# A change to a kernel

A Trainium2 kernel in raw Bass. Each change is traced through the code before it is run; then its result is given, and at the end why.

## The inputs

From the reference program:

~~~python
kernel_name = 'mk_prb_d2_jaxref_r8_40acb0'
~~~

The reference program's inputs, by name, type and shape:

~~~text
L0_attn_x: float32 [4, 512, 128]
L0_attn_W_disp: float32 [128, 256]
L0_attn_W_val: float32 [128, 128]
L0_attn_rel_pos_emb: float32 [64, 16]
L0_attn_W_strain: float32 [16, 16]
L0_attn_W_pos: float32 [16, 16]
L0_attn_W_bond: float32 [16, 1]
L0_attn_W_dmg: float32 [16, 16]
L0_attn_b_dmg: float32 [16]
L0_attn_W_dmg_out: float32 [16, 1]
L0_attn_b_dmg_out: float32 [1]
L0_attn_W_cproj: float32 [128, 128]
L0_ffn_scale: float32 [128]
L0_ffn_gate_w: float32 [16, 128]
L0_ffn_gate_b: float32 [16]
L0_ffn_mlp1_w: float32 [16, 256, 128]
L0_ffn_mlp1_b: float32 [16, 256]
L0_ffn_mlp2_w: float32 [16, 128, 128]
L0_ffn_mlp2_b: float32 [16, 128]
L1_attn_w_qkv: float32 [128, 384]
L1_attn_w_out: float32 [128, 128]
L1_ffn_rw1: float32 [128, 512]
L1_ffn_rb1: float32 [512]
L1_ffn_rw2: float32 [512, 8]
L1_ffn_rb2: float32 [8]
L1_ffn_W1: float32 [8, 128, 512]
L1_ffn_b1: float32 [8, 512]
L1_ffn_W2: float32 [8, 512, 128]
L1_ffn_b2: float32 [8, 128]
~~~

## The kernel

This version passes the check below. Parts that the changes do not touch are left out, as marked.

~~~python
from contextlib import ExitStack
import concourse.bass as bass
from concourse import mybir
F32 = mybir.dt.float32
F32R = mybir.dt.float32r
ALU = mybir.AluOpType
ACT = mybir.ActivationFunctionType
AX = mybir.AxisListType
P = 128
B, T, C = 4, 512, 128
NT = T // P
TT = B * NT
H0, BD, HS = 16, 16, 8
WIN = 64
G = 2
HG = H0 // G
PAD = WIN - 1
TP = PAD + T + 1
JQ = WIN // 4
E0, K0, I0 = 16, 4, 128
LIMIT, ALPHA = 7.0, 1.702
H1, HD = 16, 8
HQ = 4
E1, K1, FF = 8, 2, 512
FQ = FF // P
EPS = 1e-5
MASKED = -3.0e38
RING = 4
SCALE1 = float(C) ** -0.5
class Count:
    def __init__(self, sem):
        self.sem, self.n = sem, 0
    def inc(self, instruction, by=1):
        instruction.then_inc(self.sem, by)
        self.n += by
        return self.n
def chain_of(engine, count):
    def link(instruction):
        engine.wait_ge(count.sem, count.inc(instruction))
    return link
def dram_rows(tensor, offset, dims):
    return bass.AP(tensor=tensor.tensor, offset=tensor.offset + offset, ap=dims)
def build(nc, t_in, out):
    ctx = ExitStack()
    with ctx:
        def sb(name, shape, dt=F32, where=ctx):
            return where.enter_context(nc.sbuf_tensor(name, shape, dt))
        def psum(name, shape, where=ctx):
            return where.enter_context(nc.psum_tensor(name, shape, F32))
        def sem(name):
            return ctx.enter_context(nc.semaphore(name))
        ident = sb("ident", [P, P])
        ACC = sb("ACC", [P, TT, C])
# ... lines 54 to 64 left out
        last = v.max(m8[:, t, :], scores[:, t, :])
# ... lines 66 to 89 left out
def first_layer(nc, t_in, l0, sb, psum, sem, ident, ACC, nhalf, stats, mv, rstd):
# ... lines 91 to 93 left out
    tT = sb("tT", [P, B, T], F32, l0)
    w1T = sb("w1T", [P, E0, I0], F32, l0)
    w2T = sb("w2T", [P, E0, C], F32, l0)
    b1T = sb("b1T", [P, E0], F32, l0)
    route = sb("route", [P, TT, E0], F32, l0)
    wad = sb("wad", [P, G, 2, P], F32, l0)
    PT = sb("PT", [P, WIN], F32, l0)
    lred = sb("lred", [P, 2, 4, 32], F32, l0)
    mz = sb("mz", [P, JQ, WIN], F32, l0)
    bdmg = sb("bdmg", [P, 1], F32, l0)
    bdo = sb("bdo", [P, 1], F32, l0)
    wval = sb("wval", [P, C], F32, l0)
    wcp = sb("wcp", [P, G, C], F32, l0)
    lones = sb("lones", [P, 4, 32], F32, l0)
    AD = sb("AD", [P, 2, B, TP], F32, l0)
    attT = sb("attT", [P, G, 2, T], F32, l0)
    vp = sb("vp", [P, 8, HG, 32], F32, l0)
    Z = sb("Z", [P, JQ, T], F32, l0)
    d_x = [sem(f"d_x{b}") for b in range(B)]
    d_attn_w, d_gate_w, d_mlp_w, d_band0 = sem("d_attn_w"), sem("d_gate_w"), sem("d_mlp_w"), sem("d_band0")
    band = nc.dram_tensor("band", [2, 2, 32, 64, P], F32, kind="Internal").ap()
    with ExitStack() as su:
        X = sb("X", [P, TT, C], F32, su)
        XN = sb("XN", [P, TT, C], F32, su)
        TF = sb("TF", [P, TT, C], F32, su)
# ... lines 119 to 135 left out
        ones8 = sb("ones8", [P, HG], F32, su)
        mt = sb("mt", [WIN, WIN], F32, su)
        mt2 = sb("mt2", [WIN, JQ, 32, 4], F32, su)
        zero = sb("zero", [P, 2048], F32, su)
        ss = sb("ss", [P, TT], F32, su)
        r2 = sb("r2", [P, TT], F32, su)
        gsc = sb("gsc", [P, TT, E0], F32, su)
# ... lines 143 to 149 left out
        S = [psum(f"su{i}", [P, 512], su) for i in range(8)]
        block = su.enter_context(nc.Block())
# ... lines 152 to 161 left out
        def _(sp):
            for b in range(B):
                sp.dma_start(X[:, NT * b:NT * b + NT, :], x[:, NT * b:NT * b + NT, :]).then_inc(d_x[b], 16)
            wd = t_in["L0_attn_W_disp"]
            with nc.allow_non_contiguous_dma(reason="small weights"):
                sp.dma_start(wdisp[:], wd.rearrange("k (g n) -> k g n", g=G)).then_inc(d_attn_w, 16)
                for s, n in enumerate(("L0_attn_W_strain", "L0_attn_W_dmg")):
                    sp.dma_start(wrep[:, s, :], dram_rows(t_in[n], 0, [[0, HG], [BD, BD], [1, BD]])).then_inc(d_attn_w, 16)
                for s, n in enumerate(("L0_attn_W_bond", "L0_attn_W_dmg_out")):
                    sp.dma_start(wcol[:, s:s + 1], dram_rows(t_in[n], 0, [[0, HG], [1, BD], [1, 1]])).then_inc(d_attn_w, 16)
                sp.dma_start(bdmg[:], dram_rows(t_in["L0_attn_b_dmg"], 0, [[0, HG], [1, BD], [1, 1]])).then_inc(d_attn_w, 16)
                sp.dma_start(bdo[:], dram_rows(t_in["L0_attn_b_dmg_out"], 0, [[0, P], [1, 1]])).then_inc(d_attn_w, 16)
                sp.dma_start(rel[:], t_in["L0_attn_rel_pos_emb"]).then_inc(d_attn_w, 16)
                sp.dma_start(wpos[:], dram_rows(t_in["L0_attn_W_pos"], 0, [[BD, BD], [0, HG], [1, BD]])).then_inc(d_attn_w, 16)
                sp.dma_start(wval[:], t_in["L0_attn_W_val"]).then_inc(d_attn_w, 16)
                for half in range(2):
                    sp.dma_start(wcp[64 * half:64 * half + 64, :, :],
                                 t_in["L0_attn_W_cproj"].rearrange("(g r) n -> r g n", g=G)).then_inc(d_attn_w, 16)
                sp.dma_start(gw[:], t_in["L0_ffn_gate_w"]).then_inc(d_gate_w, 16)
                sp.dma_start(gb[:], dram_rows(t_in["L0_ffn_gate_b"], 0, [[0, P], [1, E0]])).then_inc(d_gate_w, 16)
                sp.dma_start(scl[:], dram_rows(t_in["L0_ffn_scale"], 0, [[1, P], [1, 1]])).then_inc(d_gate_w, 16)
                sp.dma_start(w1r[:], dram_rows(t_in["L0_ffn_mlp1_w"], 0, [[2 * C, I0], [2 * I0 * C, E0], [1, C]])).then_inc(d_mlp_w, 16)
                sp.dma_start(w2r[:], t_in["L0_ffn_mlp2_w"].rearrange("e h i -> h e i")).then_inc(d_mlp_w, 16)
                sp.dma_start(b1r[:], t_in["L0_ffn_mlp1_b"]).then_inc(d_mlp_w, 16)
                sp.dma_start(b2r[:], t_in["L0_ffn_mlp2_b"]).then_inc(d_mlp_w, 16)
            sp.wait_ge(zero_ready, 1)
            flat = band.rearrange("a k n r s -> (a k n r s)").rearrange("(p f) -> p f", p=P)
            for i in range(4):
                sp.dma_start(flat[:, 2048 * i:2048 * i + 2048], zero[:]).then_inc(d_band0, 16)
            sp.wait_ge(d_band0, 64)
        @block.gpsimd
        def _(pool):
            link = chain_of(pool, s_pool)
            link(pool.memset(ident[:], 0.0))
            pool.affine_select(out=ident[:], in_=ident[:], compare_op=ALU.not_equal, fill=1.0, base=0,
                               pattern=[[-1, P]], channel_multiplier=1).then_inc(const_ready, 1)
            pool.memset(nhalf[:], -0.5)
            link(pool.memset(ones8[:], 1.0))
            link(pool.affine_select(out=mask8[:], in_=ones8[:], compare_op=ALU.is_ge, fill=0.0, base=0,
                                    pattern=[[-BD, HG]], channel_multiplier=1))
            pool.affine_select(out=mask8[:], in_=mask8[:], compare_op=ALU.is_ge, fill=0.0, base=BD - 1,
                               pattern=[[BD, HG]], channel_multiplier=-1).then_inc(const_ready, 1)
            link(pool.memset(zero[:], 0.0))
            link(pool.affine_select(out=mt[:], in_=zero[0:WIN, 0:WIN], compare_op=ALU.is_ge, fill=MASKED,
                                    base=-PAD, pattern=[[1, WIN]], channel_multiplier=1))
            pool.tensor_copy(mt2[:], mt[:].rearrange("t (q j) -> t q j", j=4).unsqueeze(2).to_broadcast([WIN, JQ, 32, 4])
                             ).then_inc(mt_ready, 1)
            pool.memset(lones[:], 0.0)
            link(pool.memset(vp[:], 0.0))
            for hh in range(4):
                last = pool.memset(lones[:, hh, 8 * hh:8 * hh + 8], 1.0)
            link(last)
            pool.memset(AD[:, :, :, 0:PAD], 0.0)
            pool.memset(AD[:, :, :, PAD + T:TP], 0.0)
            pool.memset(xnT[:, :, 0:PAD], 0.0)
            pool.memset(xnT[:, :, PAD + T:TP], 0.0).then_inc(zero_ready, 1)
            pool.wait_ge(mv_ready, 1)
            link(pool.tensor_scalar(rstd[:], mv[:, :, 1], EPS, 1.0, ALU.add, ALU.mult))
            pool.tensor_tensor(rstd[:], rstd[:], nhalf[:], ALU.pow).then_inc(rstd_ready, 1)
            pool.wait_ge(ss_ready, 1)
            link(pool.tensor_scalar(r2[:], ss[:], 1.0 / C, EPS, ALU.mult, ALU.add))
            pool.tensor_tensor(r2[:], r2[:], nhalf[:], ALU.pow).then_inc(r2_ready, 1)
        @block.vector
        def _(v):
# ... lines 226 to 240 left out
            for s in range(2):
                for a in range(4):
                    last = v.tensor_scalar(lred[:, s, a, a:32:4], mask8[:], wcol[:, s:s + 1], None, ALU.mult)
            v.tensor_scalar(bdo[:], bdo[:], 0.5, None, ALU.mult).then_inc(blk_ready, 1)
            v.wait_ge(rstd_ready, 1)
            for t in range(TT):
                last = v.tensor_scalar(XN[:, t, :], X[:, t, :], mv[:, t, 0:1], rstd[:, t:t + 1], ALU.subtract, ALU.mult)
# ... lines 248 to 278 left out
        def _(act):
            for b in range(B):
                act.wait_ge(xnT_pe, b + 1)
                act.copy(xnT[:, b, PAD:PAD + T], S[2 + b][:, :]).then_inc(xnT_sb, 1)
            act.wait_ge(wt_pe, 1)
            act.copy(wdispT[:], S[6][:, 0:G * P]).then_inc(wt_sb, 1)
            act.wait_ge(wad_pe, 1)
            act.copy(wad[:], S[7][:]).then_inc(wad_sb, 1)
            act.wait_ge(d_gate_w, 48)
            for b in range(B):
                act.wait_ge(tT_pe, b + 1)
                act.activation(tT[:, b, :], S[2 + b][:, :], ACT.Copy, scale=scl[:, 0:1]).then_inc(tT_sb, 1)
            act.wait_ge(exp_ready, 1)
            act.activation(route[:], route[:], ACT.Exp).then_inc(exp_done, 1)
            for i in range(8):
                act.wait_ge(mlp_pe, i + 1)
                dst, e = (w1T, 4 * i) if i < 4 else (w2T, 4 * i - 16)
                act.activation(dst[:, e:e + 4, :].rearrange("p e c -> p (e c)"), S[6 + i % 2][:, :], ACT.Copy,
                               scale=1.0 if i < 4 else (LIMIT + 1.0) / 2).then_inc(mlp_sb, 1)
            for i in range(4):
                act.wait_ge(mzt_pe, i + 1)
                act.copy(mz[:, 4 * i:4 * i + 4, :].rearrange("p q t -> p (q t)"), S[4 + i % 2][:, 0:256]).then_inc(mzt_sb, 1)
# ... lines 301 to 368 left out
    items_reduced, banks_free = sem("items_reduced"), sem("banks_free")
    strain_ready, gelu_done, th_ready = sem("strain_ready"), sem("gelu_done"), sem("th_ready")
    w1_staged, h_ready, xg_ready, sig_ready, s_ready, y_ready, y_used = (
        sem(n) for n in ("w1_staged", "h_ready", "xg_ready", "sig_ready", "s_ready", "y_ready", "y_used"))
    ad_pe, ad_sb = sem("ad_pe"), sem("ad_sb")
    zm_ready, zt_ready, mx_ready, zs_ready, ex_ready = (sem(n) for n in ("zm_ready", "zt_ready", "mx_ready", "zs_ready", "ex_ready"))
    d_out = [sem("d_skew0"), sem("d_skew1")]
    d_in = [sem("d_band_in0"), sem("d_band_in1")]
    band_pe, band_act, band_dve, vw_pe, vw_sb, nd_pe, rc_ready, att_ready = (
        sem(n) for n in ("band_pe", "band_act", "band_dve", "vw_pe", "vw_sb", "nd_pe", "rc_ready", "att_ready"))
    cp_pe = sem("cp_pe")
    for g in range(G):
        with ExitStack() as lp:
            ring = sb(f"ring{g}", [P, RING, 2, B, T], F32, lp)
            xg = sb(f"xg{g}", [P, 2, T], F32, lp)
            t2 = sb(f"t2{g}", [P, 2, T], F32, lp)
            w1s = sb(f"w1s{g}", [P, I0], F32, lp)
            LG = psum(f"LG{g}", [P, 2, 2, T], lp)
            PH = psum(f"PH{g}", [P, 2, T], lp)
            PY = psum(f"PY{g}", [P, 2, 4, C], lp)
            block = lp.enter_context(nc.Block())
            N0 = g * WIN
            Q0 = g * JQ
            U0 = g * 32
            @block.gpsimd
            def _(pool):
                if g == 0:
                    pool.sem_inc(items_reduced, RING)
                    pool.sem_inc(banks_free, 2)
                    pool.sem_inc(y_used, 2)
                    pool.sem_inc(xg_ready, 1)
                def stage(it):
                    pool.tensor_copy(w1s[:], w1T[:, bass.ds(HG * g + it, 1), :]).then_inc(w1_staged, 1)
                stage(0)
                with pool.Fori(0, 7) as it:
                    pool.wait_ge(h_ready, U0 + 4 * it + 4)
                    stage(it + 1)
            @block.vector
            def _(v):
                for i in range(4):
                    v.wait_ge(ad_pe, 8 * g + 2 * i + 2)
                    v.tensor_copy(AD[:, i // 2, 2 * (i % 2) + 1, PAD:PAD + T], LG[:, i % 2, 1, :]).then_inc(ad_sb, 1)
                v.wait_ge(ad_sb, 8 * g + 8)
                def item(n, j):
                    slot = n % RING
                    v.wait_ge(items_reduced, N0 + j + 1)
                    for s, extra in ((0, PT[:, bass.ds(j, 1)]), (1, bdmg[:, 0:1])):
                        v.scalar_tensor_tensor(out=ring[:, slot, s, :, :], in0=AD[:, s, :, bass.ds(j, T)], scalar=extra,
                                               in1=AD[:, s, :, PAD:PAD + T], op0=ALU.add, op1=ALU.subtract
                                               ).then_inc(strain_ready, 1)
                def logits(par, q):
                    v.wait_ge(th_ready, Q0 + q + 1)
                    zq = Z[:, bass.ds(q, 1), :].rearrange("p o t -> p (o t)")
                    v.scalar_tensor_tensor(out=zq, in0=zq, scalar=-5.0, in1=LG[:, par, 0, :], op0=ALU.mult, op1=ALU.add
                                           ).then_inc(banks_free, 1)
                def glu_in(c, it, u):
                    v.wait_ge(h_ready, u + 1)
                    v.tensor_scalar(xg[:, c % 2, :], PH[:, c % 2, :], b1T[:, bass.ds(HG * g + it, 1)], LIMIT,
                                    ALU.add, ALU.min).then_inc(xg_ready, 1)
                def glu_out(c, u):
                    v.wait_ge(sig_ready, u + 1)
                    v.scalar_tensor_tensor(out=xg[:, c % 2, :], in0=t2[:, c % 2, :], scalar=1.0, in1=xg[:, c % 2, :],
                                           op0=ALU.add, op1=ALU.mult).then_inc(s_ready, 1)
                def combine(c, it, u):
                    v.wait_ge(y_ready, u + 1)
                    for i in range(4):
                        a = ACC[:, 4 * c + i, :]
                        ins = v.scalar_tensor_tensor(out=a, in0=PY[:, c % 2, i, :], scalar=route[:, 4 * c + i, bass.ds(HG * g + it, 1)],
                                                     in1=a, op0=ALU.mult, op1=ALU.add)
                    ins.then_inc(y_used, 1)
                def body(it, last=False):
                    j, u = 8 * it, U0 + 4 * it
                    glu_in(0, it, u)
                    item(2, j + 2)
                    glu_out(0, u)
                    item(3, j + 3)
                    glu_in(1, it, u + 1)
                    item(4, j + 4)
                    combine(0, it, u)
                    glu_out(1, u + 1)
                    item(5, j + 5)
                    logits(0, 2 * it)
                    glu_in(2, it, u + 2)
                    item(6, j + 6)
                    combine(1, it, u + 1)
                    glu_out(2, u + 2)
                    glu_in(3, it, u + 3)
                    item(7, j + 7)
                    combine(2, it, u + 2)
                    glu_out(3, u + 3)
                    if not last:
                        item(0, j + 8)
                        item(1, j + 9)
                    combine(3, it, u + 3)
                    logits(1, 2 * it + 1)
                item(0, 0)
                item(1, 1)
                with v.Fori(0, 7) as it:
                    body(it)
                body(7, True)
            @block.scalar
            def _(act):
                for i in range(4):
                    act.wait_ge(ad_pe, 8 * g + 2 * i + 1)
                    act.copy(AD[:, i // 2, 2 * (i % 2), PAD:PAD + T], LG[:, i % 2, 0, :]).then_inc(ad_sb, 1)
                def gelu(n, j):
                    slot = n % RING
                    act.wait_ge(strain_ready, 2 * (N0 + j) + 2)
                    act.activation(ring[:, slot], ring[:, slot], ACT.Gelu).then_inc(gelu_done, 1)
                def tanh(par, q):
                    act.wait_ge(items_reduced, RING + N0 + 4 * q + 4)
                    act.activation(Z[:, bass.ds(q, 1), :].rearrange("p o t -> p (o t)"), LG[:, par, 1, :], ACT.Tanh, bias=bdo[:, 0:1], scale=0.5).then_inc(th_ready, 1)
                def sig(c, u):
                    act.wait_ge(xg_ready, u + 2)
                    act.activation(t2[:, c % 2, :], xg[:, c % 2, :], ACT.Tanh, scale=ALPHA / 2).then_inc(sig_ready, 1)
                def body(it, last=False):
                    j, u = 8 * it, U0 + 4 * it
                    sig(0, u)
                    gelu(1, j + 1)
                    gelu(2, j + 2)
                    sig(1, u + 1)
                    gelu(3, j + 3)
                    gelu(4, j + 4)
                    tanh(0, 2 * it)
                    gelu(5, j + 5)
                    sig(2, u + 2)
                    gelu(6, j + 6)
                    sig(3, u + 3)
                    gelu(7, j + 7)
                    if not last:
                        gelu(0, j + 8)
                    tanh(1, 2 * it + 1)
                gelu(0, 0)
                with act.Fori(0, 7) as it:
                    body(it)
                body(7, True)
            @block.tensor
            def _(pe):
                for i in range(8):
                    s, b = i // 4, i % 4
                    bank = LG[:, (i // 2) % 2, i % 2, :]
                    if i >= 4:
                        pe.wait_ge(ad_sb, 8 * g + 4)
                    pe.matmul(bank, wad[:, g, s, :], xnT[:, b, PAD:PAD + T], start=True, stop=True).then_inc(ad_pe, 1)
                pe.wait_ge(ad_sb, 8 * g + 8)
                def reduce(n, j, q):
                    slot, par = n % RING, (n // 4) % 2
                    if n % 4 == 0:
                        pe.wait_ge(banks_free, Q0 + q + 1)
                    pe.wait_ge(gelu_done, N0 + j + 1)
                    for s in range(2):
                        for b in range(B):
                            mm = pe.matmul(LG[32 * b:32 * b + 32, par, s, :], lred[:, s, n % 4, :], ring[:, slot, s, b, :],
                                           start=(n % 4 == 0), stop=(n % 4 == 3))
                    mm.then_inc(items_reduced, 1)
                def hidden(c, u, staged):
                    pe.wait_ge(w1_staged, staged)
                    pe.wait_ge(xg_ready, u)
                    pe.matmul(PH[:, c % 2, :], w1s[:], tT[:, c, :], start=True, stop=True).then_inc(h_ready, 1)
                def expert_out(c, it, u):
                    pe.wait_ge(s_ready, u + 1)
                    pe.wait_ge(y_used, u + 1)
                    for i in range(4):
                        mm = pe.matmul(PY[:, c % 2, i, :], xg[:, c % 2, P * i:P * i + P], w2T[:, bass.ds(HG * g + it, 1), :].rearrange("p o c -> p (o c)"),
                                       start=True, stop=True)
                    mm.then_inc(y_ready, 1)
                def body(it, last=False):
                    j, u, w = 8 * it, U0 + 4 * it, HG * g + it + 1
                    reduce(0, j, 2 * it)
                    hidden(1, u + 1, w)
                    expert_out(0, it, u)
                    reduce(1, j + 1, 2 * it)
                    reduce(2, j + 2, 2 * it)
                    hidden(2, u + 2, w)
                    expert_out(1, it, u + 1)
                    reduce(3, j + 3, 2 * it)
                    hidden(3, u + 3, w)
                    reduce(4, j + 4, 2 * it + 1)
                    expert_out(2, it, u + 2)
                    reduce(5, j + 5, 2 * it + 1)
                    if not last:
                        hidden(0, u + 4, w + 1)
                    reduce(6, j + 6, 2 * it + 1)
                    expert_out(3, it, u + 3)
                    reduce(7, j + 7, 2 * it + 1)
                hidden(0, U0, HG * g + 1)
                with pe.Fori(0, 7) as it:
                    body(it)
                body(7, True)
        with ExitStack() as sm:
            zs = sb(f"zs{g}", [P, 2, 32, JQ, 4], F32, sm)
            wide = sb(f"wide{g}", [P, 2, 32, P], F32, sm)
            wtT = sb(f"wtT{g}", [P, 32, P], F32, sm)
            mx = sb(f"mx{g}", [P, 2, 32], F32, sm)
            rc = sb(f"rc{g}", [P, 2, P], F32, sm)
            ZT = psum(f"ZT{g}", [P, JQ, P], sm)
            W = [psum(f"W{g}{i}", [P, 4, P], sm) for i in range(4)]
# ... lines 566 to 570 left out
                    weigh(ti)
                    gather(ti - 1)
                gather(NT - 1)
            @block.sync
            def _(sp):
                for ti in range(NT):
                    m, par = M0 + ti, ti % 2
                    sp.wait_ge(ex_ready, m + 1)
                    for k in range(2):
                        dst = dram_rows(band, (par * 2 + k) * 32 * 64 * P, [[P + 1, 64], [64 * P, 32], [1, WIN]])
                        sp.dma_start(dst, zs[64 * k:64 * k + 64, par].rearrange("r n q j -> r n (q j)")).then_inc(d_out[par], 16)
                    sp.wait_ge(d_out[par], 32 * (m // 2 + 1))
                    if ti >= 2:
                        sp.wait_ge(band_pe, 8 * (m - 1))
                    for k in range(2):
                        sp.dma_start(wide[64 * k:64 * k + 64, par], band[par, k].rearrange("n r s -> r n s")).then_inc(d_in[par], 16)
            @block.vector
            def _(v):
                zh = Z[:, :, 0:WIN]
                v.tensor_tensor(zh, zh, mz[:], ALU.add).then_inc(zm_ready, 1)
                def weigh(ti):
                    m, par = M0 + ti, ti % 2
                    v.wait_ge(zt_ready, m + 1)
                    zt = ZT[:].rearrange("p q (n j) -> p n q j", j=4)
                    v.tensor_reduce(mx[:, par], zt, AX.XY, ALU.max).then_inc(mx_ready, 1)
                    v.wait_ge(mx_ready, m + 1)
                    if ti >= 2:
                        v.wait_ge(d_out[par], 32 * (m // 2))
                    v.tensor_tensor(zs[:, par], zt, mx[:, par].unsqueeze(2).unsqueeze(3).to_broadcast([P, 32, JQ, 4]),
                                    ALU.subtract).then_inc(zs_ready, 1)
                def gather(ti):
                    m = M0 + ti
                    for i in range(1, 8, 2):
                        v.wait_ge(band_pe, 8 * m + i + 1)
                        v.tensor_copy(wtT[:, 4 * i:4 * i + 4, :], W[i % 2][:]).then_inc(band_dve, 1)
                    v.wait_ge(nd_pe, m + 1)
                    v.reciprocal(rc[:], W[3][:, 0:2, :]).then_inc(rc_ready, 1)
                    v.wait_ge(rc_ready, m + 1)
                    v.tensor_tensor(attT[:, g, :, P * ti:P * ti + P], W[3][:, 2:4, :], rc[:], ALU.mult).then_inc(att_ready, 1)
                steps(weigh, gather)
            @block.scalar
            def _(act):
                def weigh(ti):
                    m, par = M0 + ti, ti % 2
                    act.wait_ge(zs_ready, m + 1)
                    act.activation(zs[:, par], zs[:, par], ACT.Exp).then_inc(ex_ready, 1)
                def gather(ti):
                    m = M0 + ti
                    act.wait_ge(vw_pe, m + 1)
                    act.wait_ge(nd_pe, m)
                    for hh in range(4):
                        ins = act.copy(vp[:, :, hh:HG:4, 8 * hh:8 * hh + 8],
                                       W[2][:].rearrange("p a c -> p (a c)").rearrange("p (n h e) -> p n h e", n=8, e=HS)[:, :, hh:HG:4, :])
                    ins.then_inc(vw_sb, 1)
                    for i in range(0, 8, 2):
                        act.wait_ge(band_pe, 8 * m + i + 1)
                        act.copy(wtT[:, 4 * i:4 * i + 4, :], W[i % 2][:]).then_inc(band_act, 1)
                steps(weigh, gather)
            @block.tensor
            def _(pe):
                def weigh(ti):
                    m = M0 + ti
                    pe.wait_ge(zs_ready, m)
                    for q in range(JQ):
                        mm = pe.transpose(ZT[:, q, :], Z[:, q, P * ti:P * ti + P], ident[:])
                    mm.then_inc(zt_ready, 1)
# ... lines 637 to 673 left out
    with ExitStack() as cp:
        O = [psum(f"O{i}", [P, 4, C], cp) for i in range(4)]
        block = cp.enter_context(nc.Block())
        @block.tensor
        def _(pe):
            for b in range(B):
                r = 64 * (b % 2)
                for i in range(NT):
                    for g in range(G):
                        mm = pe.matmul(O[b][:, i, :], attT[r:r + 64, g, b // 2, P * i:P * i + P], wcp[r:r + 64, g, :],
                                       start=(g == 0), stop=(g == G - 1))
                mm.then_inc(cp_pe, 1)
        @block.vector
        def _(v):
            for b in range(B):
                v.wait_ge(cp_pe, b + 1)
                a = ACC[:, NT * b:NT * b + NT, :]
                v.tensor_tensor(a, a, O[b][:], ALU.add)
def second_layer(nc, t_in, out, l1, sb, psum, sem, ident, ACC, nhalf, stats, mv, rstd):
# ... lines 693 to 712 left out
    with ExitStack() as su:
        wqkv = sb("wqkv", [P, 3, C], F32, su)
        XN = sb("XN2", [P, TT, C], F32, su)
# ... lines 716 to 718 left out
        HR = sb("HR", [P, FQ, B, T], F32, su)
# ... lines 720 to 727 left out
        S = [psum(f"sv{i}", [P, 512], su) for i in range(8)]
        block = su.enter_context(nc.Block())
# ... lines 730 to 736 left out
        def _(sp):
            with nc.allow_non_contiguous_dma(reason="small weights"):
                sp.dma_start(wqkv[:], t_in["L1_attn_w_qkv"].rearrange("k (s n) -> k s n", s=3)).then_inc(d_w[0], 16)
                sp.dma_start(wv[:], t_in["L1_attn_w_qkv"][:, 2 * C:3 * C]).then_inc(d_w[0], 16)
                sp.dma_start(rw1[:], t_in["L1_ffn_rw1"]).then_inc(d_w[0], 16)
                sp.dma_start(rb1r[:], t_in["L1_ffn_rb1"].rearrange("(a p) -> a p", p=P)).then_inc(d_w[0], 16)
                sp.dma_start(rw2[:], t_in["L1_ffn_rw2"].rearrange("(a p) e -> p a e", p=P)).then_inc(d_w[0], 16)
                sp.dma_start(rb2[:], dram_rows(t_in["L1_ffn_rb2"], 0, [[0, P], [1, E1]])).then_inc(d_w[0], 16)
                sp.dma_start(b1r[:], t_in["L1_ffn_b1"].rearrange("e (a p) -> (e a) p", p=P)).then_inc(d_w[0], 16)
                sp.dma_start(b2r1[:], t_in["L1_ffn_b2"]).then_inc(d_w[0], 16)
                sp.dma_start(W1[:], t_in["L1_ffn_W1"].rearrange("e k f -> k e f")).then_inc(d_w[1], 16)
                sp.dma_start(W2[:], t_in["L1_ffn_W2"].rearrange("e (a p) c -> p e a c", p=P)).then_inc(d_w[1], 16)
                sp.wait_ge(w_zero, 1)
                wout = t_in["L1_attn_w_out"].rearrange("(q h e) n -> h e q n", q=HQ, e=HD)
                for hh in range(4):
                    sp.dma_start(wo[32 * hh:32 * hh + HD, :, :], wout[hh]).then_inc(d_w[2], 16)
            sp.wait_ge(d_w[1], 32)
            sp.wait_ge(d_w[2], 64)
# ... lines 755 to 789 left out
        def _(v):
            link = chain_of(v, s_dve)
            for t in range(TT):
                last = v.bn_stats(stats[:, t, :], ACC[:, t, :])
            link(last)
            for t in range(TT):
                last = v.bn_aggr(mv[:, t, :], stats[:, t, :])
            last.then_inc(mv_ready, 1)
            v.wait_ge(rstd_ready, 1)
            for t in range(TT):
                last = v.tensor_scalar(XN[:, t, :], ACC[:, t, :], mv[:, t, 0:1], rstd[:, t:t + 1], ALU.subtract, ALU.mult)
            last.then_inc(xn_ready, 1)
            v.wait_ge(b_pe, 1)
            v.tensor_copy(b1c[:].rearrange("p e a -> p (e a)"), S[0][:, 0:E1 * FQ])
            v.tensor_copy(rb1c[:], S[0][:, 64:64 + FQ]).then_inc(b_sb, 1)
            v.wait_ge(sc_pe, 1)
            v.wait_ge(w_ready, 1)
            link(v.tensor_tensor(sc[:], S[1][:, 0:TT * E1].rearrange("p (t e) -> p t e", e=E1),
                                 rb2[:].unsqueeze(1).to_broadcast([P, TT, E1]), ALU.add))
            top_k_route(v, link, sc, gate, m8, gt, eq, c0, c1, small, E1, K1, exp_ready, exp_done).then_inc(gate_ready, 1)
            for i in range(4):
                v.wait_ge(gt_pe, i + 1)
                v.tensor_copy(gateT[:, 4 * i:4 * i + 4, :].rearrange("e t p -> e (t p)"), S[2 + i % 2][0:E1, :]).then_inc(gt_sb, 1)
            for i in range(4):
                v.wait_ge(b2_pe, i + 1)
                a = ACC[:, 4 * i:4 * i + 4, :].rearrange("p t c -> p (t c)")
                v.tensor_tensor(a, a, S[2 + i % 2][:, :], ALU.add).then_inc(b2_sb, 1)
        @block.scalar
        def _(act):
            for b in range(B):
                act.wait_ge(xT_pe, b + 1)
                act.copy(xT[:, b, :], S[2 + b][:, :]).then_inc(xT_sb, 1)
            act.wait_ge(b_sb, 1)
            for i in range(16):
                a, b = i % 4, i // 4
                act.wait_ge(hr_pe, i + 1)
                act.activation(HR[:, a, b, :], S[2 + i % 6][:, :], ACT.Relu, bias=rb1c[:, a:a + 1]).then_inc(hr_sb, 1)
            act.wait_ge(exp_ready, 1)
            act.activation(gate[:], gate[:], ACT.Exp).then_inc(exp_done, 1)
# ... lines 829 to 864 left out
    KS = sb("KS", [P, HQ, T], F32R, l1)
    QS = sb("QS", [P, HQ, T], F32R, l1)
    hi = sb("hi", [P, 2, 2, T], F32, l1)
    XB = sb("XB", [P, T], F32, l1)
    VA = sb("VA", [P, NT, H1, 32], F32, l1)
    MX = sb("MX", [P, NT, HQ, 4], F32, l1)
    NX = sb("NX", [P, NT, HQ, 4, 32], F32, l1)
    EX = sb("EX", [P, 2, 4, NT, T], F32, l1)
    ND = sb("ND", [P, 2, T], F32, l1)
    RC = sb("RC", [P, T], F32, l1)
    AT = sb("AT", [P, HQ, T], F32, l1)
    HB = sb("HB", [P, 2, FQ, T], F32, l1)
    SS = psum("SS", [P, 2, 2, T], l1)
    PHh = psum("PHh", [P, 2, T], l1)
    PYy = psum("PYy", [P, 4, C], l1)
    PN = psum("PN", [P, T], l1)
    block = l1.enter_context(nc.Block())
# ... lines 882 to 887 left out
    USES = len(tasks)
# ... lines 889 to 894 left out
    h_ready, h_relu, y_ready, y_used, d_done = (sem(n) for n in ("h_ready1", "h_relu", "y_ready1", "y_used1", "d_done"))
    UH, UE = E1 * FQ, E1
    def slot_of(name):
        return use[name] % 2
    def is_filled(b, name):
        return USES * b + use[name] + 1
    def may_fill(b, name):
        return (USES // 2) * b + use[name] // 2 + 1
    def is_emptied(b, name):
        return may_fill(b, name) + 1
# ... lines 905 to 908 left out
    def pieces(first, end):
        return [(*blocks[n // 4], n % 4) for n in range(first, end)]
    def after_scores(h):
        return 12 + 3 * h // 2, 12 + 3 * (h + 1) // 2
    @block.sync
    def _(sp):
        with sp.Fori(0, B) as b:
            sp.wait_ge(freed[slot_of("o")], is_emptied(b, "o"))
            sp.dma_start(outd[:, bass.ds(NT * b, NT), :], ACC[:, bass.ds(NT * b, NT), :]).then_inc(d_done, 16)
        sp.wait_ge(d_done, 16 * B)
    @block.gpsimd
    def _(pool):
        pool.sem_inc(freed[0], 1)
        pool.sem_inc(freed[1], 1)
        pool.sem_inc(h_relu, 2)
        pool.sem_inc(y_ready, 2)
        pool.sem_inc(y_used, 1)
        pool.sem_inc(nd_copied, 1)
        pool.sem_inc(at_ready, 2)
        pool.memset(NX[:], 0.0)
        pool.memset(VA[:], 0.0).then_inc(ms_ready, 1)
        pool.wait_ge(ms_ready, 1)
        pool.memset(VA[:, :, :, HD:HD + 1], 1.0).then_inc(ms_ready, 1)
    @block.tensor
    def _(pe):
        def fill(b, name):
            pe.wait_ge(freed[slot_of(name)], may_fill(b, name))
            return SS[:, slot_of(name), :, :]
# ... lines 937 to 1138 left out
_OUT = ((B, T, C), "float32")
def kernel(**inputs):
# ... lines 1141 to 1145 left out
    for name in inputs:
        a = np.ascontiguousarray(inputs[name])
        arrays[f"in_{name}"] = a
        handles[name] = nc.dram_tensor(f"in_{name}", a.shape, mybir.dt.from_np(a.dtype), kind="ExternalInput").ap()
    out = nc.dram_tensor("out", _OUT[0], F32, kind="ExternalOutput").ap()
# ... lines 1151 to 1153 left out
~~~

## The check

Each version is built for the chip and then run in the instruction-level simulator with its race detector on. The run must end, and the outputs must be finite and agree with the reference within bounds. A version can fail by a data race, a semaphore race, a deadlock, NaN or inf, wrong values, a read of memory that it has not written, or a refusal by the build. The simulator fills memory that was never written with NaN and refuses most reads of bytes that still belong to an earlier tile.

## Change 1, to the kernel above

~~~diff
--- before.py
+++ after.py
@@ -26,6 +26,8 @@
 EPS = 1e-5
 MASKED = -3.0e38
 RING = 4
+PE_ITEMS = (1, 4, 6)
+NPE = len(PE_ITEMS)
 SCALE1 = float(C) ** -0.5
 class Count:
     def __init__(self, sem):
@@ -105,9 +107,10 @@
     wval = sb("wval", [P, C], F32, l0)
     wcp = sb("wcp", [P, G, C], F32, l0)
     lones = sb("lones", [P, 4, 32], F32, l0)
+    DHL = sb("DHL", [P, 2, B, TP], F32R, l0)
+    eyes = sb("eyes", [P, 2, P], F32R, l0)
     AD = sb("AD", [P, 2, B, TP], F32, l0)
     attT = sb("attT", [P, G, 2, T], F32, l0)
-    vp = sb("vp", [P, 8, HG, 32], F32, l0)
     Z = sb("Z", [P, JQ, T], F32, l0)
     d_x = [sem(f"d_x{b}") for b in range(B)]
     d_attn_w, d_gate_w, d_mlp_w, d_band0 = sem("d_attn_w"), sem("d_gate_w"), sem("d_mlp_w"), sem("d_band0")
@@ -136,7 +139,6 @@
         ones8 = sb("ones8", [P, HG], F32, su)
         mt = sb("mt", [WIN, WIN], F32, su)
         mt2 = sb("mt2", [WIN, JQ, 32, 4], F32, su)
-        zero = sb("zero", [P, 2048], F32, su)
         ss = sb("ss", [P, TT], F32, su)
         r2 = sb("r2", [P, TT], F32, su)
         gsc = sb("gsc", [P, TT, E0], F32, su)
@@ -187,7 +189,7 @@
             sp.wait_ge(zero_ready, 1)
             flat = band.rearrange("a k n r s -> (a k n r s)").rearrange("(p f) -> p f", p=P)
             for i in range(4):
-                sp.dma_start(flat[:, 2048 * i:2048 * i + 2048], zero[:]).then_inc(d_band0, 16)
+                sp.dma_start(flat[:, 2048 * i:2048 * i + 2048], Z[:, 0:4, :].rearrange("p q t -> p (q t)")).then_inc(d_band0, 16)
             sp.wait_ge(d_band0, 64)
         @block.gpsimd
         def _(pool):
@@ -195,19 +197,19 @@
             link(pool.memset(ident[:], 0.0))
             pool.affine_select(out=ident[:], in_=ident[:], compare_op=ALU.not_equal, fill=1.0, base=0,
                                pattern=[[-1, P]], channel_multiplier=1).then_inc(const_ready, 1)
+            pool.memset(Z[:, 4:8, 0:32], 0.0)
             pool.memset(nhalf[:], -0.5)
             link(pool.memset(ones8[:], 1.0))
             link(pool.affine_select(out=mask8[:], in_=ones8[:], compare_op=ALU.is_ge, fill=0.0, base=0,
                                     pattern=[[-BD, HG]], channel_multiplier=1))
             pool.affine_select(out=mask8[:], in_=mask8[:], compare_op=ALU.is_ge, fill=0.0, base=BD - 1,
                                pattern=[[BD, HG]], channel_multiplier=-1).then_inc(const_ready, 1)
-            link(pool.memset(zero[:], 0.0))
-            link(pool.affine_select(out=mt[:], in_=zero[0:WIN, 0:WIN], compare_op=ALU.is_ge, fill=MASKED,
+            link(pool.memset(Z[:, 0:4, :], 0.0))
+            link(pool.affine_select(out=mt[:], in_=Z[0:WIN, 0, 0:WIN], compare_op=ALU.is_ge, fill=MASKED,
                                     base=-PAD, pattern=[[1, WIN]], channel_multiplier=1))
             pool.tensor_copy(mt2[:], mt[:].rearrange("t (q j) -> t q j", j=4).unsqueeze(2).to_broadcast([WIN, JQ, 32, 4])
                              ).then_inc(mt_ready, 1)
-            pool.memset(lones[:], 0.0)
-            link(pool.memset(vp[:], 0.0))
+            link(pool.memset(lones[:], 0.0))
             for hh in range(4):
                 last = pool.memset(lones[:, hh, 8 * hh:8 * hh + 8], 1.0)
             link(last)
@@ -241,6 +243,8 @@
             for s in range(2):
                 for a in range(4):
                     last = v.tensor_scalar(lred[:, s, a, a:32:4], mask8[:], wcol[:, s:s + 1], None, ALU.mult)
+            v.tensor_copy(eyes[:, 0, :], ident[:])
+            v.tensor_scalar(eyes[:, 1, :], ident[:], -1.0, None, ALU.mult)
             v.tensor_scalar(bdo[:], bdo[:], 0.5, None, ALU.mult).then_inc(blk_ready, 1)
             v.wait_ge(rstd_ready, 1)
             for t in range(TT):
@@ -370,13 +374,14 @@
     strain_ready, gelu_done, th_ready = sem("strain_ready"), sem("gelu_done"), sem("th_ready")
     w1_staged, h_ready, xg_ready, sig_ready, s_ready, y_ready, y_used = (
         sem(n) for n in ("w1_staged", "h_ready", "xg_ready", "sig_ready", "s_ready", "y_ready", "y_used"))
-    ad_pe, ad_sb = sem("ad_pe"), sem("ad_sb")
+    ad_pe, ad_sb, dh_ready, dl_ready = sem("ad_pe"), sem("ad_sb"), sem("dh_ready"), sem("dl_ready")
+    sd_ready, sd_taken = sem("sd_ready"), sem("sd_taken")
     zm_ready, zt_ready, mx_ready, zs_ready, ex_ready = (sem(n) for n in ("zm_ready", "zt_ready", "mx_ready", "zs_ready", "ex_ready"))
     d_out = [sem("d_skew0"), sem("d_skew1")]
     d_in = [sem("d_band_in0"), sem("d_band_in1")]
     band_pe, band_act, band_dve, vw_pe, vw_sb, nd_pe, rc_ready, att_ready = (
         sem(n) for n in ("band_pe", "band_act", "band_dve", "vw_pe", "vw_sb", "nd_pe", "rc_ready", "att_ready"))
-    cp_pe = sem("cp_pe")
+    vp_zero, cp_pe = sem("vp_zero"), sem("cp_pe")
     for g in range(G):
         with ExitStack() as lp:
             ring = sb(f"ring{g}", [P, RING, 2, B, T], F32, lp)
@@ -384,18 +389,27 @@
             t2 = sb(f"t2{g}", [P, 2, T], F32, lp)
             w1s = sb(f"w1s{g}", [P, I0], F32, lp)
             LG = psum(f"LG{g}", [P, 2, 2, T], lp)
-            PH = psum(f"PH{g}", [P, 2, T], lp)
-            PY = psum(f"PY{g}", [P, 2, 4, C], lp)
+            SD = psum(f"SD{g}", [P, 2, T], lp)
+            PH = psum(f"PH{g}", [P, T], lp)
+            PY = psum(f"PY{g}", [P, 4, C], lp)
             block = lp.enter_context(nc.Block())
             N0 = g * WIN
             Q0 = g * JQ
             U0 = g * 32
+            D0 = g * 8
+            def runs(engine, body):
+                with engine.Fori(0, 3) as it:
+                    body(it, 32, 32)
+                body(3, 32, 0)
+                with engine.Fori(4, 7) as it:
+                    body(it, 0, 0)
+                body(7, 0, None)
             @block.gpsimd
             def _(pool):
                 if g == 0:
                     pool.sem_inc(items_reduced, RING)
                     pool.sem_inc(banks_free, 2)
-                    pool.sem_inc(y_used, 2)
+                    pool.sem_inc(y_used, 1)
                     pool.sem_inc(xg_ready, 1)
                 def stage(it):
                     pool.tensor_copy(w1s[:], w1T[:, bass.ds(HG * g + it, 1), :]).then_inc(w1_staged, 1)
@@ -409,21 +423,23 @@
                     v.wait_ge(ad_pe, 8 * g + 2 * i + 2)
                     v.tensor_copy(AD[:, i // 2, 2 * (i % 2) + 1, PAD:PAD + T], LG[:, i % 2, 1, :]).then_inc(ad_sb, 1)
                 v.wait_ge(ad_sb, 8 * g + 8)
-                def item(n, j):
+                def item(n, j, t0):
                     slot = n % RING
                     v.wait_ge(items_reduced, N0 + j + 1)
                     for s, extra in ((0, PT[:, bass.ds(j, 1)]), (1, bdmg[:, 0:1])):
-                        v.scalar_tensor_tensor(out=ring[:, slot, s, :, :], in0=AD[:, s, :, bass.ds(j, T)], scalar=extra,
-                                               in1=AD[:, s, :, PAD:PAD + T], op0=ALU.add, op1=ALU.subtract
-                                               ).then_inc(strain_ready, 1)
-                def logits(par, q):
+                        if s == 0 or n not in PE_ITEMS:
+                            ins = v.scalar_tensor_tensor(out=ring[:, slot, s, :, t0:T], in0=AD[:, s, :, bass.ds(j + t0, T - t0)],
+                                                         scalar=extra, in1=AD[:, s, :, PAD + t0:PAD + T],
+                                                         op0=ALU.add, op1=ALU.subtract)
+                    ins.then_inc(strain_ready, 1)
+                def logits(par, q, t0):
                     v.wait_ge(th_ready, Q0 + q + 1)
-                    zq = Z[:, bass.ds(q, 1), :].rearrange("p o t -> p (o t)")
-                    v.scalar_tensor_tensor(out=zq, in0=zq, scalar=-5.0, in1=LG[:, par, 0, :], op0=ALU.mult, op1=ALU.add
+                    zq = Z[:, bass.ds(q, 1), t0:T].rearrange("p o t -> p (o t)")
+                    v.scalar_tensor_tensor(out=zq, in0=zq, scalar=-5.0, in1=LG[:, par, 0, t0:T], op0=ALU.mult, op1=ALU.add
                                            ).then_inc(banks_free, 1)
                 def glu_in(c, it, u):
                     v.wait_ge(h_ready, u + 1)
-                    v.tensor_scalar(xg[:, c % 2, :], PH[:, c % 2, :], b1T[:, bass.ds(HG * g + it, 1)], LIMIT,
+                    v.tensor_scalar(xg[:, c % 2, :], PH[:], b1T[:, bass.ds(HG * g + it, 1)], LIMIT,
                                     ALU.add, ALU.min).then_inc(xg_ready, 1)
                 def glu_out(c, u):
                     v.wait_ge(sig_ready, u + 1)
@@ -433,75 +449,88 @@
                     v.wait_ge(y_ready, u + 1)
                     for i in range(4):
                         a = ACC[:, 4 * c + i, :]
-                        ins = v.scalar_tensor_tensor(out=a, in0=PY[:, c % 2, i, :], scalar=route[:, 4 * c + i, bass.ds(HG * g + it, 1)],
+                        ins = v.scalar_tensor_tensor(out=a, in0=PY[:, i, :], scalar=route[:, 4 * c + i, bass.ds(HG * g + it, 1)],
                                                      in1=a, op0=ALU.mult, op1=ALU.add)
                     ins.then_inc(y_used, 1)
-                def body(it, last=False):
+                def body(it, t0, t0_next):
                     j, u = 8 * it, U0 + 4 * it
                     glu_in(0, it, u)
-                    item(2, j + 2)
+                    item(2, j + 2, t0)
                     glu_out(0, u)
-                    item(3, j + 3)
+                    item(3, j + 3, t0)
                     glu_in(1, it, u + 1)
-                    item(4, j + 4)
+                    item(4, j + 4, t0)
                     combine(0, it, u)
                     glu_out(1, u + 1)
-                    item(5, j + 5)
-                    logits(0, 2 * it)
+                    item(5, j + 5, t0)
+                    logits(0, 2 * it, t0)
                     glu_in(2, it, u + 2)
-                    item(6, j + 6)
+                    item(6, j + 6, t0)
                     combine(1, it, u + 1)
                     glu_out(2, u + 2)
                     glu_in(3, it, u + 3)
-                    item(7, j + 7)
+                    item(7, j + 7, t0)
                     combine(2, it, u + 2)
                     glu_out(3, u + 3)
-                    if not last:
-                        item(0, j + 8)
-                        item(1, j + 9)
+                    if t0_next is not None:
+                        item(0, j + 8, t0_next)
+                        item(1, j + 9, t0_next)
                     combine(3, it, u + 3)
-                    logits(1, 2 * it + 1)
-                item(0, 0)
-                item(1, 1)
-                with v.Fori(0, 7) as it:
-                    body(it)
-                body(7, True)
+                    logits(1, 2 * it + 1, t0)
+                item(0, 0, 32)
+                v.wait_ge(dh_ready, g + 1)
+                v.tensor_tensor(DHL[:, 1], AD[:, 1], DHL[:, 0].bitcast(F32), ALU.subtract).then_inc(dl_ready, 1)
+                item(1, 1, 32)
+                runs(v, body)
             @block.scalar
             def _(act):
                 for i in range(4):
                     act.wait_ge(ad_pe, 8 * g + 2 * i + 1)
                     act.copy(AD[:, i // 2, 2 * (i % 2), PAD:PAD + T], LG[:, i % 2, 0, :]).then_inc(ad_sb, 1)
-                def gelu(n, j):
-                    slot = n % RING
-                    act.wait_ge(strain_ready, 2 * (N0 + j) + 2)
-                    act.activation(ring[:, slot], ring[:, slot], ACT.Gelu).then_inc(gelu_done, 1)
-                def tanh(par, q):
+                def gelu(n, it, t0):
+                    j, slot = 8 * it + n, n % RING
+                    act.wait_ge(strain_ready, N0 + j + 1)
+                    if n not in PE_ITEMS:
+                        tiles = ring[:, slot, :, :, t0:T]
+                        act.activation(tiles, tiles, ACT.Gelu).then_inc(gelu_done, 1)
+                        return
+                    f = 2 * (NPE * (D0 + it) + PE_ITEMS.index(n))
+                    act.wait_ge(sd_ready, f + 1)
+                    act.activation(ring[:, slot, 1, 0:2, t0:T], SD[:, :, t0:T], ACT.Gelu, bias=bdmg[:, 0:1]).then_inc(sd_taken, 1)
+                    tiles = ring[:, slot, 0, :, t0:T]
+                    act.activation(tiles, tiles, ACT.Gelu)
+                    act.wait_ge(sd_ready, f + 2)
+                    act.activation(ring[:, slot, 1, 2:4, t0:T], SD[:, :, t0:T], ACT.Gelu, bias=bdmg[:, 0:1]).then_inc(gelu_done, 1)
+                def tanh(par, q, t0):
                     act.wait_ge(items_reduced, RING + N0 + 4 * q + 4)
-                    act.activation(Z[:, bass.ds(q, 1), :].rearrange("p o t -> p (o t)"), LG[:, par, 1, :], ACT.Tanh, bias=bdo[:, 0:1], scale=0.5).then_inc(th_ready, 1)
+                    act.activation(Z[:, bass.ds(q, 1), t0:T].rearrange("p o t -> p (o t)"), LG[:, par, 1, t0:T], ACT.Tanh,
+                                   bias=bdo[:, 0:1], scale=0.5).then_inc(th_ready, 1)
                 def sig(c, u):
                     act.wait_ge(xg_ready, u + 2)
                     act.activation(t2[:, c % 2, :], xg[:, c % 2, :], ACT.Tanh, scale=ALPHA / 2).then_inc(sig_ready, 1)
-                def body(it, last=False):
-                    j, u = 8 * it, U0 + 4 * it
+                def body(it, t0, t0_next):
+                    u = U0 + 4 * it
                     sig(0, u)
-                    gelu(1, j + 1)
-                    gelu(2, j + 2)
+                    gelu(1, it, t0)
+                    gelu(2, it, t0)
                     sig(1, u + 1)
-                    gelu(3, j + 3)
-                    gelu(4, j + 4)
-                    tanh(0, 2 * it)
-                    gelu(5, j + 5)
+                    gelu(3, it, t0)
+                    gelu(4, it, t0)
+                    tanh(0, 2 * it, t0)
+                    gelu(5, it, t0)
                     sig(2, u + 2)
-                    gelu(6, j + 6)
+                    gelu(6, it, t0)
                     sig(3, u + 3)
-                    gelu(7, j + 7)
-                    if not last:
-                        gelu(0, j + 8)
-                    tanh(1, 2 * it + 1)
-                gelu(0, 0)
-                with act.Fori(0, 7) as it:
-                    body(it)
-                body(7, True)
+                    gelu(7, it, t0)
+                    if t0_next is not None:
+                        gelu(0, it + 1, t0_next)
+                    tanh(1, 2 * it + 1, t0)
+                act.wait_ge(ad_sb, 8 * g + 8)
+                if g:
+                    act.wait_ge(items_reduced, RING + N0)
+                act.copy(DHL[:, 0], AD[:, 1]).then_inc(dh_ready, 1)
+                gelu(0, 0, 32)
+                runs(act, body)
             @block.tensor
             def _(pe):
                 for i in range(8):
@@ -511,51 +540,71 @@
                         pe.wait_ge(ad_sb, 8 * g + 4)
                     pe.matmul(bank, wad[:, g, s, :], xnT[:, b, PAD:PAD + T], start=True, stop=True).then_inc(ad_pe, 1)
                 pe.wait_ge(ad_sb, 8 * g + 8)
-                def reduce(n, j, q):
+                def reduce(n, j, q, t0):
                     slot, par = n % RING, (n // 4) % 2
                     if n % 4 == 0:
                         pe.wait_ge(banks_free, Q0 + q + 1)
                     pe.wait_ge(gelu_done, N0 + j + 1)
                     for s in range(2):
                         for b in range(B):
-                            mm = pe.matmul(LG[32 * b:32 * b + 32, par, s, :], lred[:, s, n % 4, :], ring[:, slot, s, b, :],
+                            mm = pe.matmul(LG[32 * b:32 * b + 32, par, s, t0:T], lred[:, s, n % 4, :], ring[:, slot, s, b, t0:T],
                                            start=(n % 4 == 0), stop=(n % 4 == 3))
                     mm.then_inc(items_reduced, 1)
+                def strain(n, it, half, t0):
+                    if half:
+                        pe.wait_ge(sd_taken, NPE * (D0 + it) + PE_ITEMS.index(n) + 1)
+                    for part in range(2):
+                        for i in range(2):
+                            pe.matmul(SD[:, i, t0:T], eyes[:, 0, :], DHL[:, part, 2 * half + i, bass.ds(8 * it + n + t0, T - t0)],
+                                      start=(part == 0), stop=False)
+                    for part in range(2):
+                        for i in range(2):
+                            mm = pe.matmul(SD[:, i, t0:T], eyes[:, 1, :], DHL[:, part, 2 * half + i, PAD + t0:PAD + T],
+                                           start=False, stop=(part == 1))
+                    mm.then_inc(sd_ready, 1)
                 def hidden(c, u, staged):
                     pe.wait_ge(w1_staged, staged)
-                    pe.wait_ge(xg_ready, u)
-                    pe.matmul(PH[:, c % 2, :], w1s[:], tT[:, c, :], start=True, stop=True).then_inc(h_ready, 1)
+                    pe.wait_ge(xg_ready, u + 1)
+                    pe.matmul(PH[:], w1s[:], tT[:, c, :], start=True, stop=True).then_inc(h_ready, 1)
                 def expert_out(c, it, u):
                     pe.wait_ge(s_ready, u + 1)
                     pe.wait_ge(y_used, u + 1)
                     for i in range(4):
-                        mm = pe.matmul(PY[:, c % 2, i, :], xg[:, c % 2, P * i:P * i + P], w2T[:, bass.ds(HG * g + it, 1), :].rearrange("p o c -> p (o c)"),
+                        mm = pe.matmul(PY[:, i, :], xg[:, c % 2, P * i:P * i + P], w2T[:, bass.ds(HG * g + it, 1), :].rearrange("p o c -> p (o c)"),
                                        start=True, stop=True)
                     mm.then_inc(y_ready, 1)
-                def body(it, last=False):
+                def body(it, t0, t0_next):
                     j, u, w = 8 * it, U0 + 4 * it, HG * g + it + 1
-                    reduce(0, j, 2 * it)
+                    reduce(0, j, 2 * it, t0)
+                    strain(1, it, 1, t0)
                     hidden(1, u + 1, w)
                     expert_out(0, it, u)
-                    reduce(1, j + 1, 2 * it)
-                    reduce(2, j + 2, 2 * it)
+                    reduce(1, j + 1, 2 * it, t0)
+                    strain(4, it, 0, t0)
+                    reduce(2, j + 2, 2 * it, t0)
                     hidden(2, u + 2, w)
                     expert_out(1, it, u + 1)
-                    reduce(3, j + 3, 2 * it)
+                    reduce(3, j + 3, 2 * it, t0)
+                    strain(4, it, 1, t0)
                     hidden(3, u + 3, w)
-                    reduce(4, j + 4, 2 * it + 1)
+                    reduce(4, j + 4, 2 * it + 1, t0)
+                    strain(6, it, 0, t0)
                     expert_out(2, it, u + 2)
-                    reduce(5, j + 5, 2 * it + 1)
-                    if not last:
+                    reduce(5, j + 5, 2 * it + 1, t0)
+                    strain(6, it, 1, t0)
+                    if t0_next is not None:
                         hidden(0, u + 4, w + 1)
-                    reduce(6, j + 6, 2 * it + 1)
+                    reduce(6, j + 6, 2 * it + 1, t0)
+                    if t0_next is not None:
+                        strain(1, it + 1, 0, t0_next)
                     expert_out(3, it, u + 3)
-                    reduce(7, j + 7, 2 * it + 1)
+                    reduce(7, j + 7, 2 * it + 1, t0)
                 hidden(0, U0, HG * g + 1)
-                with pe.Fori(0, 7) as it:
-                    body(it)
-                body(7, True)
+                pe.wait_ge(dl_ready, g + 1)
+                strain(1, 0, 0, 32)
+                runs(pe, body)
         with ExitStack() as sm:
+            vp = sb(f"vp{g}", [P, 8, HG, 32], F32, sm)
             zs = sb(f"zs{g}", [P, 2, 32, JQ, 4], F32, sm)
             wide = sb(f"wide{g}", [P, 2, 32, P], F32, sm)
             wtT = sb(f"wtT{g}", [P, 32, P], F32, sm)
@@ -571,6 +620,9 @@
                     weigh(ti)
                     gather(ti - 1)
                 gather(NT - 1)
+            @block.gpsimd
+            def _(pool):
+                pool.memset(vp[:], 0.0).then_inc(vp_zero, 1)
             @block.sync
             def _(sp):
                 for ti in range(NT):
@@ -617,6 +669,7 @@
                 def gather(ti):
                     m = M0 + ti
                     act.wait_ge(vw_pe, m + 1)
+                    act.wait_ge(vp_zero, g + 1)
                     act.wait_ge(nd_pe, m)
                     for hh in range(4):
                         ins = act.copy(vp[:, :, hh:HG:4, 8 * hh:8 * hh + 8],
~~~

### Trace

1. Inventory, in diff order.
- `PE_ITEMS = (1, 4, 6)`, `NPE = 3`.
- `DHL` [P,2,B,TP] and `eyes` [P,2,P], both F32R, enter `l0`. `vp` leaves `l0` and `zero` leaves setup.
- The band-clearing DMA reads `Z[:, 0:4, :]`. Pool memsets `Z[:, 4:8, 0:32]` and `Z[:, 0:4, :]`, `mt` selects from `Z`, and the `lones` memset takes the link.
- DVE writes `eyes` from `ident`.
- Semaphores `dh_ready, dl_ready, sd_ready, sd_taken, vp_zero` are new.
- PSUM gains `SD`; `PH` and `PY` become single; the `y_used` seed is 1.
- `runs` unrolls with `t0` = 32 for trips 0..3 and 0 for trips 4..7.
- `item, logits, gelu, tanh, reduce` take `t0`. `strain_ready` is incremented once per item. `strain` is new on PE.
- `hidden` waits `u + 1`.
- `vp{g}` enters `sm`, with a Pool memset and an ACT wait.

2. Space. TP = 576, so `DHL` is 18432 B and `eyes` 1024 B; less `vp` 8192, the loop grows by 11264 B. The printed `l0` tensors total 113992 B. Adding ident and ACC (8704) and the loop (65536 + 4096 + 4096 + 512 = 74240) gives 196936 B. If `xnT` has the AD row shape it is 9216 more: 206152 against about 212,800. Small tensors sit in left-out lines, so the total cannot be closed, but what is printed fits. The weighing phase has vp 8192, zs 16384, wide 32768, wtT 16384, mx 256 and rc 1024, 75008 in all and close to the loop. PSUM: LG 4 + SD 2 + PH 1 + PY 1 = 8 banks, exactly full.

3. Setup order. Does the DMA see zeros? `link(pool.memset(Z[:, 0:4, :], 0.0))` waits for completion before the select, and `zero_ready` comes later on Pool. The DMA's full count is awaited by `sp.wait_ge(d_band0, 64)`, and `Z` is rewritten only in the next block. Closed. `lones` is linked before its partial memsets of 1.0. `eyes` reads `ident`; the wait on `const_ready` is in left-out lines, though `mask8`, used just above, is finished by the second `const_ready`, after ident's.

4. DHL. ACT waits `ad_sb >= 8g+8`, then `act.copy(DHL[:, 0], AD[:, 1]).then_inc(dh_ready, 1)`. AD's pads were zeroed in setup, so every byte is written. DVE waits `dh_ready >= g+1`, subtracts the bitcast high part and increments `dl_ready`. PE waits `dl_ready >= g+1` before `strain(1, 0, 0, 32)`, so both halves are ordered for it. Both matmul operands are F32R and the output is fp32 PSUM of at most 512 columns. At g=1, the previous loop and its block have ended.

5. SD handshake. For it=0, n=1: f=0. Half 0 makes `sd_ready` 1; ACT reads it and makes `sd_taken` 1; half 1 waits `3*0+0+1 = 1`, makes `sd_ready` 2, and ACT waits 2. n=4: half 0 follows `reduce(1)`, which waited for gelu 1, whose increment is on the last SD read; then f=2. n=6: half 0 follows `reduce(4)`. Item 1 of the next trip follows `reduce(6)`. At it=7 the last values are `sd_taken` 24 and `sd_ready` 48. At g=1, D0=8, and 3*8+1 = 25 follows on. Each `start=True` clears a bank whose group has ended; the two `i` values are separate banks, so neither clears the other's bits.

6. Ring writes. ACT now writes `ring[..., 1]` for PE items. Could PE still read that slot? ACT waits `strain_ready >= N0+j+1`, and DVE had waited `items_reduced >= N0+j+1`; with seed 4 this means item j-4 is reduced. Ordered. The untagged middle gelu precedes the one carrying `gelu_done` on ACT's FIFO.

7. Single PH and PY. `hidden(1)` waits `xg_ready >= u+2`: seed 1 plus glu_in(0) gives 2, so PH has been read. At g=1, 1+32 = 33 = U0+1. `expert_out(0)` needs `y_used` 1, the seed; chunk 1 needs 2, combine(0). xg reuse: glu_in(2) comes after combine(0), glu_in(3) after combine(1).

8. Deadlock, middle trip. PE's `strain(4, it, 1)` needs gelu(4)'s first read, which needs item 4, needing reduce(0), already past. `hidden(3)` needs glu_in(2), behind logits(0), behind tanh(0), behind gelu(4)'s second half and reduce(3); both PE parts precede hidden(3). `hidden(0, u+4)` needs glu_in(3), which needs hidden(3) and glu_out(2), whose sig(2) follows gelu(5). `strain(6, it, 1)` needs ACT at gelu(6), after sig(2). The final trip omits the next items consistently on the three engines. No cycle.

9. Skipped columns. For it<=3, j<=31, and t<32 gives t+j<=62<63, all masked. `reduce`, `tanh` and `logits` agree on t0:T. So `Z[:, 0:8, 0:32]` is never written by either loop. At g=0 it holds the setup zeros.

10. What does it hold at g=1? `v.tensor_tensor(zh, zh, mz[:], ALU.add)` runs in each g over `Z[:, :, 0:WIN]`. The mask is MASKED where t+j-63<0, so at g=0 the first 8 q by 32 columns become 0 + (-3.0e38) = -3.0e38. Previously g=1's tanh overwrote all T columns. Now it starts at 32, `logits` likewise, and the setup memsets are not repeated. At g=1 the add gives -3.0e38 + -3.0e38 = -6.0e38. The fp32 limit is about 3.4e38, so the result is -inf, in every partition.

11. Consequence. `pe.transpose(ZT[:, q, :], Z[:, q, ...], ident[:])` takes those -inf values at ti=0. The Trainium skill describes a transpose as a MATMUL in transpose mode against identity; if 0 × inf is formed, NaN spreads. If values merely pass, the max over j stays finite (j>=63-t is unmasked), `zs` becomes -inf and Exp gives 0, harmless numerically. Either way a non-finite value exists in `Z`. Left-out lines of the weighing phase might touch Z, but none printed resets it.

12. vp. Pool's memset makes `vp_zero` g+1 and ACT waits for it before its copies; PE's later use is partly in left-out lines behind `vw_sb`. Closed as far as printed.

13. Weighing. The handshakes of the strain path, the single banks and the space close. The fault that stands is the second mask addition over columns that g=1 no longer rewrites, certain on every schedule. The forecast is an infinity on the way, in the second group's weighing phase, possibly NaN after the transpose. The remaining chance of passing is that the transpose carries -inf intact and nothing objects before Exp turns it into 0.

Verdict before the run: it produces NaN or inf (chance of passing: 21 in 100).

### Result

The version produced NaN or inf.

~~~text
NonfiniteError: ZT1 has 32768 nonfinite elements, 12.5%
~~~

## Trying a fix

Step 10 found this fault. ZT1 is the second group's transpose output; its 32768 elements are 128 partitions × 8 q × 32 columns of the doubly masked `Z[:, 0:8, 0:32]`, 12.5% of 128 × 16 × 128. That region must be zero again before g=1's addition.

~~~diff
--- before.py
+++ after.py
@@ -412,4 +412,6 @@
                     pool.sem_inc(y_used, 1)
                     pool.sem_inc(xg_ready, 1)
+                else:
+                    pool.memset(Z[:, 0:8, 0:32], 0.0)
                 def stage(it):
                     pool.tensor_copy(w1s[:], w1T[:, bass.ds(HG * g + it, 1), :]).then_inc(w1_staged, 1)
~~~

The memset precedes `stage(0)` in g=1's loop block, after the first weighing and before the second. Trips 0 to 3 touch only columns from 32 and later trips only q from 8, so nothing there overlaps it. The later `w1_staged` increment and the block's end cover its completion. The addition then gives -3.0e38 again. No space or count changes. A value or race fault in g=1's weighing or the second layer could still be hidden. Chance of passing: 85 in 100.

The patched version passed the check.

The run confirms that refilling the skipped region before g=1's addition is enough for the check; the patched version was not run on a chip. The patch cures the fault and keeps all of the change, though `stage(0)` at g=1 now queues behind the memset on Pool. "That region must be zero again" is too strong: leaving it at -3.0e38 and not adding the mask there would also do.

## Why change 1 failed

The deciding rule is the code's own arithmetic together with the check's demand for finite values: a mask close to the fp32 limit may be added only once to each fill of the buffer. Before the change, `tanh` and `logits` rewrote all T columns of `Z` in each group, so each addition met fresh finite values.

On a chip, if the transpose passes -inf, the finite row maximum makes Exp give 0, as wanted. Whether the array forms 0 × inf is open, so harm is unclear (not run).

The trace in hindsight. Steps 9 and 10 decided it and hold. Recounted, the byte totals of step 2 (113992, 196936, 206152, 75008) and the semaphore totals of step 5 (24, 48) hold. Step 11 left open whether the transpose forms NaN; the count in the message does not settle it, since each column of `Z` in the skipped region holds -inf in every partition and either case gives the same count. It does settle that non-finite values in the intermediate `ZT1` fail the check. The sum in step 2 assumed the shape of `xnT`. Steps 2, 3, 11 and 12 touched left-out lines; the patched version keeps the same handshakes and buffers and passes the check, so the doubts about space, setup, strain and `vp` do not stand in the way of it.

To carry over. When a change stops writing part of a buffer that outlives a loop and is updated in place each trip, compute that part's value on the second trip: a fill done once in setup does not replace a rewrite per trip, and a mask near the fp32 limit overflows when added twice.
